# Three-layer graph network with signed neighbour sums and gated updates

A Trainium2 kernel in raw Bass, and a series of changes to it. Each change is traced through the code, then its result is given.

At N = 4096 and D = 64 the kernel walks the adjacency matrix three times in NB = 8 blocks of NS = 16 steps, two 128-row chunks per step. Pass 0 transposes the blocks on TensorE, copies them to SBUF and spills them to DRAM; passes 1 and 2 read them back, and TensorE accumulates neighbour sums in PSUM. In pass 2 VectorE builds 0/1 masks of the chunks, reads the matrix diagonal that TensorE widens into bank `WIDE`, subtracts each node's own term in `save3`, and shares the softmax and gate arithmetic of `tail3_step` with ScalarE one block behind the sums. `below` selects a form with extra sums for negative entries; without it the tail uses banks 4 to 7 as `G4` and banks 0 and 1 as `U4`. Counting semaphores order the engines, and `dve.drain()` orders VectorE against itself.

## The inputs

The reference program's inputs, by name, type and shape:

~~~text
x: float32 [4096, 64]
adj: float32 [4096, 4096]
L0_gnn_t: float32 [1]
L1_gnn_weight: float32 [64, 64]
L2_gnn_W: float32 [64, 64]
L2_gnn_b: float32 [64]
L3_gnn_W_gat: float32 [64, 64]
L3_gnn_a_gat: float32 [128, 1]
L3_gnn_w_ih_e: float32 [192, 128]
L3_gnn_w_hh_e: float32 [192, 64]
L3_gnn_b_ih_e: float32 [192]
L3_gnn_b_hh_e: float32 [192]
L3_gnn_w_ih_n: float32 [192, 64]
L3_gnn_w_hh_n: float32 [192, 64]
L3_gnn_b_ih_n: float32 [192]
L3_gnn_b_hh_n: float32 [192]
~~~

## The kernel

This version passes the check below.

~~~python
from contextlib import ExitStack
import numpy as np
import concourse.bass as bass
from concourse import mybir
F32 = mybir.dt.float32
F32R = mybir.dt.float32r
BF16 = mybir.dt.bfloat16
ALU = mybir.AluOpType
ACT = mybir.ActivationFunctionType
AX_X = mybir.AxisListType.X
P = 128
EPS = 1e-5
F_CONST, B_CONST, R_CONST = 1.0, 0.1, 0.01
ALPHA = 0.2
NEG_INF = -9000000000000000.0
ABSENT = -3.0e38
def gnn_stack(nc, x, adj, bd1, w2s, b2, wgat_t2, a2, wih_n_t, b_in, we1, we2, haug, out):
    N, D = x.shape
    RT = N // P
    IT = 4
    BLK = IT * P
    NB = N // BLK
    NQ = 4
    QC = N // NQ
    NT = N // P
    NS = NT // 2
    SQ = NS // NQ
    G3 = 3 * D
    EV = G3 + 2
    GT = 4
    NG = NT // GT
    NSLOT = 4
    turned_dram = nc.dram_tensor("turned_adj", (NB, NG, P, GT * BLK), F32, kind="Internal").ap()
    turned_chunks = turned_dram.rearrange("b (q g) p n -> b q p g n", q=NQ)
    adj_blocks = adj.rearrange("(b t p) j -> b p t j", t=IT, p=P)
    x_rows = x.rearrange("(t p) d -> p t d", p=P)
    out_rows = out.rearrange("(b t p) d -> b p t d", t=IT, p=P)
    with ExitStack() as ctx:
        def sb(name, shape, dt=F32):
            return ctx.enter_context(nc.sbuf_tensor(name, shape, dt))
        def sem(name):
            return ctx.enter_context(nc.semaphore(name))
        PS = ctx.enter_context(nc.psum_tensor("PS", [P, 8, 512], F32))
        TURN, ACC_A, ACC_P, ACC_M, ACC_N, TAIL, TAIL2 = 0, 2, 3, 4, 5, 6, 7
        G4 = PS[:, 4:8, :]
        U4 = PS[:, 0:2, 0:2 * G3].rearrange("p b (h g) -> p b h g", h=2)
        G1, U1 = PS[:, 6:7, :], PS[:, 0, :]
        WIDE = 1
        nat = sb("nat", [P, NQ, IT, QC])
        chunk = nat[:].rearrange("p q t (k n) -> p q (t k) n", n=BLK)
        spill = sb("spill", [P, NSLOT * GT * BLK])
        groups = spill[:].rearrange("p (g k n) -> p g k n", g=NSLOT, k=GT)
        H3T = spill[0:D, 0:N]
        low = spill[:, N:N + 4 * BLK].rearrange("p (k n) -> p k n", k=4)
        own = spill[:, N + 4 * BLK:N + 8 * BLK].rearrange("p (k n) -> p k n", k=4)
        pos = sb("pos", [P, 8, BLK], F32R)
        neg = sb("neg", [P, 4, BLK], F32R)
        X = sb("X", [P, RT, D])
        H_buf = sb("H_buf", [P, RT * 2 * D])
        H01 = H_buf[:].rearrange("p (t d) -> p t d", t=RT)
        H3 = H_buf[:, 0:RT * D].rearrange("p (t d) -> p t d", t=RT)
        RH, PN, NN, OO = (H_buf[:, RT * D + k * 2 * IT * D:RT * D + (k + 1) * 2 * IT * D]
                          .rearrange("p (k t d) -> p k t d", k=2, t=IT) for k in range(4))
        H2 = sb("H2", [P, RT, D])
        H3HL = sb("H3HL", [P, RT, 2 * D], F32R)
        hT = sb("hT", [D + 2, BLK])
        saved = sb("saved", [P, 4, BLK])
        diag_sq = sb("diag_sq", [P, IT, P])
        ident = sb("ident", [P, P])
        ones = sb("ones", [P, D])
        dN = sb("dN", [P, RT])
        b2_sb = sb("b2_sb", [P, D])
        b_in_sb = sb("b_in_sb", [P, D])
        bd1_sb = sb("bd1_sb", [P, 2 * D])
        w2s_sb = sb("w2s_sb", [P, D])
        wg_sb = sb("wg_sb", [D, 2 * D])
        a2_sb = sb("a2_sb", [D, 2])
        wn_sb = sb("wn_sb", [D, G3])
        we1_sb = sb("we1_sb", [P, EV])
        we2_sb = sb("we2_sb", [P, EV])
        haug_sb = sb("haug_sb", [D + 2, 512])
        v2_sb = sb("v2_sb", [P, G3])
        eps_sb = sb("eps_sb", [P, 1])
        LG = 8
        xc = sb("xc", [P, LG, D])
        sq = sb("sq", [P, LG, D])
        st = sb("st", [P, 5, LG])
        hrow = sb("hrow", [P, IT, D])
        wrow = sb("wrow", [P, IT, D])
        sgn_blk = sb("sgn_blk", [P, IT, NQ])
        pos_blk = sb("pos_blk", [P, IT, NQ])
        sgn_n = sb("sgn_n", [P, RT])
        pos_n = sb("pos_n", [P, RT])
        junk_a = sb("junk_a", [P, QC], BF16)
        junk_v = sb("junk_v", [P, QC], BF16)
        dsign = sb("dsign", [P, 2, RT])
        cnt = sb("cnt", [P, RT, 3])
        pen = sb("pen", [P, RT, 2])
        below_p = sb("below_p", [P, 1])
        any_below = sb("any_below", [1, 1], mybir.dt.int32)
        V = sb("V", [P, IT, 3])
        E = sb("E", [P, IT, 3])
        sm = sb("sm", [P, 4, IT])
        row_term = sb("row_term", [P, 2, IT])
        pr = sb("pr", [P, IT, 2])
        T1 = sb("T1", [P, IT, G3])
        TH = sb("TH", [P, 2, IT, 2 * D])
        x_loaded = [sem(f"x_loaded{i}") for i in range(RT // LG)]
        bd1_loaded = sem("bd1_loaded")
        w_loaded = sem("w_loaded")
        nat_loaded = [sem(f"nat_loaded{i}") for i in range(NQ)]
        ident_made = sem("ident_made")
        consts_made = sem("consts_made")
        prod_made = sem("prod_made")
        prod_saved = sem("prod_saved")
        turned = sem("turned")
        spilled = [sem(f"spilled{i}") for i in range(NSLOT)]
        step_used = sem("step_used")
        even_out = sem("even_out")
        odd_out = sem("odd_out")
        signs_done = sem("signs_done")
        above_done = sem("above_done")
        counts_taken = sem("counts_taken")
        masked = sem("masked")
        acc_full = sem("acc_full")
        acc_saved = sem("acc_saved")
        sums_a = sem("sums_a")
        var_ready = sem("var_ready")
        std_ready = sem("std_ready")
        h_ready = sem("h_ready")
        tail_ready = sem("tail_ready")
        rows_ready = sem("rows_ready")
        hT_made = sem("hT_made")
        hT_saved = sem("hT_saved")
        hT_block = sem("hT_block")
        diag_made = sem("diag_made")
        diag_wide = sem("diag_wide")
        v_ready = sem("v_ready")
        e_ready = sem("e_ready")
        p_ready = sem("p_ready")
        t_ready = sem("t_ready")
        g_ready = sem("g_ready")
        r_ready = sem("r_ready")
        pn_ready = sem("pn_ready")
        n_ready = sem("n_ready")
        out_ready = sem("out_ready")
        stored = sem("stored")
        below_counted = sem("below_counted")
        below_summed = sem("below_summed")
        any_below_ready = sem("any_below_ready")
        block = ctx.enter_context(nc.Block())
        def over_blocks(eng, body, last_apart):
            body(0, True, False)
            with eng.Fori(1, NB - 1 if last_apart else NB) as b:
                body(b, False, False)
            if last_apart:
                body(NB - 1, False, True)
        def either_way(eng, pass3):
            eng.wait_ge(any_below_ready, 1)
            some = eng.value_load(any_below[0:1, 0:1], min_val=0, max_val=1)
            with eng.If(some != 0):
                pass3(True)
            with eng.Else():
                pass3(False)
        def sums_saved(b, below):
            return 2 * NB + b * (4 if below else 2)
        def group_free(eng, b, g):
            if not (isinstance(b, int) and b == 0 and g < NSLOT):
                eng.wait_ge(spilled[g % NSLOT], 16 * (b * (NG // NSLOT) + g // NSLOT))
        def all_spilled(eng):
            for k in range(NSLOT):
                eng.wait_ge(spilled[k], 16 * (NG // NSLOT) * NB)
        @block.sync
        def _(sp):
            for g in range(RT // LG):
                sp.dma_start(X[:, g * LG:(g + 1) * LG, :], x_rows[:, g * LG:(g + 1) * LG, :]).then_inc(x_loaded[g], 16)
            sp.dma_start(bd1_sb[:], bd1).then_inc(bd1_loaded, 16)
            def load_adj(b, q):
                sp.dma_start(nat[:, q, :, :], adj_blocks[b, :, :, q * QC:(q + 1) * QC]).then_inc(nat_loaded[q], 16)
            def spill_group(b, g):
                sp.wait_ge(even_out, b * NS + (g + 1) * GT // 2)
                sp.wait_ge(odd_out, b * NS + (g + 1) * GT // 2)
                sp.dma_start(turned_dram[b, g], spill[:, (g % NSLOT) * GT * BLK:(g % NSLOT + 1) * GT * BLK])\
                  .then_inc(spilled[g % NSLOT], 16)
            def load_turned(b, q):
                sp.dma_start(chunk[:, q, :, :].rearrange("p (g k) n -> p g (k n)", k=GT),
                             turned_chunks[b, q]).then_inc(nat_loaded[q], 16)
            for q in range(NQ):
                load_adj(0, q)
            with sp.Fori(1, NB) as b:
                for q in range(NQ):
                    spill_group(b - 1, 2 * q)
                    spill_group(b - 1, 2 * q + 1)
                    sp.wait_ge(turned, (b - 1) * NT + (q + 1) * 2 * SQ + 4)
                    load_adj(b, q)
            for g in range(NG):
                spill_group(NB - 1, g)
            for k in range(NSLOT):
                sp.wait_ge(spilled[k], 16 * (NG // NSLOT) * (NB - 1))
            sp.wait_ge(turned, NB * NT)
            sp.wait_ge(signs_done, NB * NQ * IT)
            sp.wait_ge(above_done, NB * NQ * IT)
            for q in range(NQ):
                load_turned(0, q)
            all_spilled(sp)
            for p in (1, 2):
                if p == 2:
                    for q in range(NQ):
                        sp.wait_ge(step_used, (NB - 1) * NS + (q + 1) * SQ)
                        load_turned(0, q)
                with sp.Fori(1, NB) as b:
                    for q in range(NQ):
                        sp.wait_ge(step_used, ((p - 1) * NB + b - 1) * NS + (q + 1) * SQ)
                        load_turned(b, q)
        @block.gpsimd
        def _(pool):
            nc.gpsimd.memset(ident[:], 0.0)
            pool.drain()
            nc.gpsimd.affine_select(out=ident[:], in_=ident[:], compare_op=ALU.not_equal, fill=1.0, base=0,
                                    pattern=[[-1, P]], channel_multiplier=1).then_inc(ident_made, 1)
            with nc.allow_non_contiguous_dma(reason="the diagonal"):
                loads = [(w2s_sb, w2s), (wg_sb, wgat_t2), (a2_sb, a2), (wn_sb, wih_n_t),
                         (we1_sb, we1), (we2_sb, we2), (haug_sb, haug),
                         (b2_sb, b2.to_broadcast([P, D])), (b_in_sb, b_in.to_broadcast([P, D]))]
                for dst, src in loads:
                    pool.dma_start(dst[:, 0:src.shape[1]], src).then_inc(w_loaded, 16)
                diag = bass.AP(tensor=adj.tensor, offset=adj.offset, ap=[[N + 1, P], [P * (N + 1), RT], [1, 1]])
                pool.dma_start(dN[:].rearrange("p (t o) -> p t o", o=1), diag).then_inc(w_loaded, 16)
            with pool.Fori(0, NB) as b:
                pool.wait_ge(out_ready, b * IT + IT)
                pool.dma_start(out_rows[b], X[:, bass.ds(b * IT, IT), :]).then_inc(stored, 16)
            pool.wait_ge(stored, 16 * NB)
        N_LOADS = 10
        @block.tensor
        def _(pe):
            def turn(b, s):
                if s % SQ == 0:
                    pe.wait_ge(nat_loaded[(s // SQ) % NQ], 16 * (b + s // NS + 1))
                for c in (2 * s, 2 * s + 1):
                    q, k = (c // (2 * SQ)) % NQ, c % (2 * SQ)
                    for it in range(IT):
                        ins = pe.transpose(PS[:, TURN + c % 2, it * P:(it + 1) * P],
                                           nat[:, q, it, k * P:(k + 1) * P], ident[:])
                    ins.then_inc(turned, 1)
            def products(p, b, s, below):
                cs = (2 * s, 2 * s + 1)
                for c in cs:
                    A = groups[:, (c // GT) % NSLOT, c % GT, :] if p == 0 else chunk[:, c // (2 * SQ), c % (2 * SQ), :]
                    if p == 0:
                        ins = pe.matmul(PS[:, ACC_A, :], H01[:, c, :], A, start=c == 0, stop=c == NT - 1)
                    else:
                        half = slice(D * (c % 2), D * (c % 2) + D)
                        ins = pe.matmul(PS[half, ACC_A, :], (H2, H3)[p - 1][:, c, :], A, start=c < 2, stop=c >= NT - 2)
                if p == 2:
                    if s == NS - 1:
                        ins.then_inc(sums_a, 1)
                    for c in cs if below else ():
                        half = slice(D * (c % 2), D * (c % 2) + D)
                        pe.matmul(PS[half, ACC_N, :], H3[:, c, :], low[:, c % 4, :], start=c < 2, stop=c >= NT - 2)
                    if s == 0 and not (isinstance(b, int) and b == 0):
                        pe.wait_ge(acc_saved, sums_saved(b, below))
                    for c in cs:
                        ins = pe.matmul(PS[:, ACC_P, :], H3HL[:, c, :], pos[:, c % 8, :], start=c == 0, stop=c == NT - 1)
                    for c in cs if below else ():
                        ins = pe.matmul(PS[:, ACC_M, :], H3HL[:, c, :], neg[:, c % 4, :], start=c == 0, stop=c == NT - 1)
                if p > 0:
                    ins.then_inc(step_used, 1)
                elif s == NS - 1:
                    ins.then_inc(acc_full, 1)
            def tail12(p, b):
                pe.wait_ge(acc_saved, p * NB + b + 1)
                for it in range(IT):
                    rows = saved[:, 0, it * P:(it + 1) * P]
                    w, n = ((bd1_sb, 2 * D), (w2s_sb, D))[p]
                    ins = pe.matmul(PS[:, TAIL, it * n:(it + 1) * n], rows, w[:], start=True, stop=True)
                ins.then_inc(tail_ready, 1)
            def turn_h3(b):
                for it in range(IT):
                    ins = pe.transpose(PS[0:D, TAIL2, it * P:(it + 1) * P], hrow[:, it, :], ident[:])
                ins.then_inc(hT_made, 1)
            def tail3(b, it, below):
                cols = slice(it * P, (it + 1) * P)
                if it == 0:
                    pe.wait_ge(acc_saved, sums_saved(b + 1, below))
                    pe.wait_ge(hT_block, b + 1)
                elif below:
                    pe.wait_ge(pn_ready, b * IT + it)
                G = G1[:, 0, :] if below else G4[:, it, :]
                U = U1[:, 0:G3] if below else U4[:, it // 2, it % 2, :]
                pe.matmul(G, hT[:, cols], haug_sb[:], start=True, stop=False, skip_group_check=True)
                pe.matmul(G[:, D:D + EV], saved[:, 1, cols], we1_sb[:], start=False, stop=not below, skip_group_check=True)
                if below:
                    pe.matmul(G[:, D:D + EV], saved[:, 2, cols], we2_sb[:], start=False, stop=True, skip_group_check=True)
                    pe.matmul(U1[:, G3:2 * G3], saved[:, 3, cols], v2_sb[:], start=True, stop=True)
                ins = pe.matmul(U, saved[:, 0, cols], v2_sb[:], start=True, stop=True)
                if below or it == IT - 1:
                    ins.then_inc(tail_ready, 1)
            def widen_diag(b, below):
                pe.wait_ge(diag_made, b + 1)
                if not (isinstance(b, int) and b == 0):
                    pe.wait_ge(pn_ready, b * (IT if below else 1))
                pe.matmul(PS[0:D, WIDE, :], ones[:], diag_sq[:].rearrange("p t q -> p (t q)"),
                          start=True, stop=True).then_inc(diag_wide, 1)
            def pass_block(p, below=False):
                def body(b, first, last):
                    for s in range(NS):
                        if p == 0:
                            pe.wait_ge(even_out, b * NS + s + 1)
                            pe.wait_ge(odd_out, b * NS + s + 1)
                            if not (last and s == NS - 1):
                                turn(b, s + 1)
                        elif s % SQ == 0:
                            pe.wait_ge(nat_loaded[s // SQ], 16 * (p * NB + b + 1))
                        if s == 0 and not first:
                            pe.wait_ge(acc_saved, p * NB + b if p < 2 else sums_saved(b - 1, below) + (2 if below else 1))
                        if first and p == 0 and (2 * s) % LG == 0:
                            pe.wait_ge(h_ready, 2 * s // LG + 1)
                        if first and p > 0 and s == 0:
                            pe.wait_ge(rows_ready, p * NB)
                        if p == 2:
                            pe.wait_ge(masked, b * NS + s + 1)
                        if not first and p == 1 and s == 8:
                            pe.wait_ge(rows_ready, NB + b)
                        products(p, b, s, below)
                        if not first and p < 2 and s == 2:
                            tail12(p, b - 1)
                        if not first and p == 1 and s == 8:
                            turn_h3(b - 1)
                        if not first and p == 2 and s in ((1, 4, 7, 10) if below else (1, 2, 3, 4)):
                            tail3(b - 1, (s - 1) // (3 if below else 1), below)
                        if p == 2 and s == NS - 2:
                            widen_diag(b, below)
                return body
            pe.wait_ge(ident_made, 1)
            pe.wait_ge(consts_made, 1)
            turn(0, 0)
            pe.wait_ge(bd1_loaded, 16)
            over_blocks(pe, pass_block(0), True)
            pe.wait_ge(w_loaded, 16 * N_LOADS)
            pe.matmul(PS[:, TAIL2, 0:2], wg_sb[:], a2_sb[:], start=True, stop=True)
            pe.matmul(PS[:, TAIL2, 2:2 + G3], wg_sb[:], wn_sb[:], start=True, stop=True).then_inc(prod_made, 1)
            tail12(0, NB - 1)
            pe.wait_ge(below_counted, 1)
            pe.matmul(PS[0:1, TAIL2, 0:1], below_p[:], ones[:, 0:1], start=True, stop=True).then_inc(below_summed, 1)
            over_blocks(pe, pass_block(1), False)
            tail12(1, NB - 1)
            pe.wait_ge(rows_ready, 2 * NB)
            turn_h3(NB - 1)
            pe.wait_ge(hT_saved, NB)
            def pass3(below):
                over_blocks(pe, pass_block(2, below), False)
                for it in range(IT):
                    tail3(NB - 1, it, below)
            either_way(pe, pass3)
        @block.scalar
        def _(act):
            def out_even(b, s):
                g, k = divmod(2 * s, GT)
                act.wait_ge(turned, b * NT + 2 * s + 1)
                if k == 0:
                    group_free(act, b, g)
                nc.scalar.copy(groups[:, g % NSLOT, k, :], PS[:, TURN, :]).then_inc(even_out, 1)
            def count_signs(b, s, first):
                q, it = s // SQ, s % SQ
                act.drain()
                if s == 0 and not first:
                    act.wait_ge(counts_taken, b)
                nc.scalar.activation(junk_a[:], nat[:, q, it, :], ACT.Sign,
                                     accum_out=sgn_blk[:, it, q:q + 1]).then_inc(signs_done, 1)
            def save(p, b):
                act.wait_ge(*((acc_full, b + 1) if p == 0 else (step_used, (b + 1) * NS)))
                nc.scalar.copy(saved[:, 0, :], PS[:, ACC_A, :]).then_inc(acc_saved, 1)
            def deviations(n_before, tiles):
                act.wait_ge(var_ready, n_before + 1)
                nc.scalar.activation(st[:, 3, 0:tiles], st[:, 2, 0:tiles], ACT.Sqrt, bias=eps_sb[:],
                                     scale=1.0 / D).then_inc(std_ready, 1)
            def save_h3t(b):
                act.wait_ge(hT_made, b + 1)
                nc.scalar.copy(H3T[:, bass.ds(b * BLK, BLK)], PS[0:D, TAIL2, :]).then_inc(hT_saved, 1)
            def fetch_hT(b):
                nc.scalar.copy(hT[0:D, :], H3T[:, bass.ds(b * BLK, BLK)]).then_inc(hT_block, 1)
            def a1(u, G, n):
                act.wait_ge(v_ready, u + 1)
                nc.scalar.activation(E[:, 0:n, :], V[:, 0:n, :], ACT.Exp)
                nc.scalar.activation(TH[:, 0, 0:n, :], G[:, :, D:3 * D], ACT.Tanh, scale=0.5).then_inc(e_ready, 1)
            def a2_(u, U, n):
                act.wait_ge(p_ready, u + 1)
                for k in range(n):
                    src = U[:, 0:G3] if n == 1 else U[:, k // 2, k % 2, :]
                    ins = nc.scalar.activation(T1[:, k, :], src, ACT.Copy, scale=pr[:, k, 0:1])
                ins.then_inc(t_ready, 1)
            def a3(u, n):
                act.wait_ge(g_ready, u + 1)
                nc.scalar.activation(TH[:, 1, 0:n, :], T1[:, 0:n, 0:2 * D], ACT.Tanh, scale=0.5).then_inc(r_ready, 1)
            def a4(u, n):
                act.wait_ge(pn_ready, u + 1)
                nc.scalar.activation(NN[:, :, 0:n, :], PN[:, :, 0:n, :], ACT.Tanh).then_inc(n_ready, 1)
            def tail3_step(b, s, below):
                if below:
                    t, k = divmod(s - 2, 3)
                    if not 0 <= t < IT:
                        return
                    u, G, U, n = b * IT + t, G1, U1, 1
                else:
                    if s not in (6, 8, 10):
                        return
                    k, u, G, U, n = (s - 6) // 2, b, G4, U4, IT
                if k == 0:
                    a1(u, G, n)
                if k == 1:
                    a2_(u, U, n)
                    a3(u, n)
                if k == 2:
                    a4(u, n)
            def pass_block(p, below=False):
                def body(b, first, last):
                    for s in range(NS):
                        if p == 0:
                            out_even(b, s)
                        if not first and s == 0 and p < 2:
                            save(p, b - 1)
                        if p == 0 and first and s // SQ + 1 < RT // LG and s % 2 == 0:
                            deviations(2 * (s // SQ + 1) + s % SQ // 2, LG)
                        if p == 0:
                            count_signs(b, s, first)
                        if not first and p < 2 and s == 5:
                            deviations(2 * (RT // LG) + p * NB + b - 1, IT)
                        if not first and p == 1 and s == 10:
                            save_h3t(b - 1)
                        if p == 2:
                            if not first:
                                tail3_step(b - 1, s, below)
                            if s == NS - 2:
                                fetch_hT(b)
                return body
            act.wait_ge(consts_made, 1)
            for n in range(2):
                deviations(n, LG)
            over_blocks(act, pass_block(0), True)
            save(0, NB - 1)
            deviations(2 * (RT // LG) + NB - 1, IT)
            all_spilled(act)
            over_blocks(act, pass_block(1), False)
            save(1, NB - 1)
            deviations(2 * (RT // LG) + 2 * NB - 1, IT)
            save_h3t(NB - 1)
            act.drain()
            def pass3(below):
                over_blocks(act, pass_block(2, below), False)
                for s in range(NS):
                    tail3_step(NB - 1, s, below)
            either_way(act, pass3)
        @block.vector
        def _(dve):
            def wide(col, n):
                return col.rearrange("p (t o) -> p t o", o=1).to_broadcast([P, n, D])
            def norm_a(src, tiles):
                dve.tensor_reduce(st[:, 0, 0:tiles], src, AX_X, ALU.add)
                dve.drain()
                dve.tensor_scalar(st[:, 1, 0:tiles], st[:, 0, 0:tiles], 1.0 / D, None, ALU.mult)
                dve.drain()
                dve.tensor_tensor(xc[:, 0:tiles, :], src, wide(st[:, 1, 0:tiles], tiles), ALU.subtract)
                dve.drain()
                dve.tensor_tensor(sq[:, 0:tiles, :], xc[:, 0:tiles, :], xc[:, 0:tiles, :], ALU.mult)
                dve.drain()
                dve.tensor_reduce(st[:, 2, 0:tiles], sq[:, 0:tiles, :], AX_X, ALU.add).then_inc(var_ready, 1)
            def norm_b(dst, tiles, n_before):
                dve.wait_ge(std_ready, n_before + 1)
                dve.reciprocal(st[:, 4, 0:tiles], st[:, 3, 0:tiles])
                dve.drain()
                return dve.scalar_tensor_tensor(dst, xc[:, 0:tiles, :], 0.0, wide(st[:, 4, 0:tiles], tiles),
                                                ALU.max, ALU.mult)
            def out_odd(b, s):
                g, k = divmod(2 * s + 1, GT)
                dve.wait_ge(turned, b * NT + 2 * s + 2)
                if k == 1:
                    group_free(dve, b, g)
                dve.tensor_copy(groups[:, g % NSLOT, k, :], PS[:, TURN + 1, :]).then_inc(odd_out, 1)
            def count_above(b, s):
                q, it = s // SQ, s % SQ
                dve.drain()
                dve.tensor_scalar(junk_v[:], nat[:, q, it, :], 0.0, None, ALU.is_gt, ALU.add,
                                  accum_out=pos_blk[:, it, q:q + 1]).then_inc(above_done, 1)
            def take_counts(b):
                dve.drain()
                dve.wait_ge(signs_done, (b + 1) * NQ * IT)
                dve.tensor_reduce(sgn_n[:, bass.ds(b * IT, IT)], sgn_blk[:], AX_X, ALU.add)
                dve.tensor_reduce(pos_n[:, bass.ds(b * IT, IT)], pos_blk[:], AX_X, ALU.add).then_inc(counts_taken, 1)
            def tail1_a(b):
                t = bass.ds(b * IT, IT)
                dve.wait_ge(tail_ready, b + 1)
                Q = PS[:, TAIL, :].rearrange("p (t n) -> p t n", t=IT)
                dve.tensor_tensor(wrow[:], Q[:, :, 0:D], H01[:, t, 0:D], ALU.mult)
                dve.tensor_tensor(X[:, t, :], X[:, t, :], Q[:, :, D:2 * D], ALU.add)
                dve.drain()
                dve.tensor_reduce(row_term[:, 0, :], wrow[:], AX_X, ALU.add)
                dve.drain()
                dve.tensor_scalar(row_term[:, 1, :], row_term[:, 0, :], -R_CONST, F_CONST, ALU.mult, ALU.add)
                dve.drain()
                dve.tensor_tensor(X[:, t, :], X[:, t, :], wide(row_term[:, 1, :], IT), ALU.add)
                dve.drain()
                norm_a(X[:, t, :], IT)
            def tail1_b(b):
                norm_b(H2[:, bass.ds(b * IT, IT), :], IT, 2 * (RT // LG) + b).then_inc(rows_ready, 1)
            def tail2_a(b):
                t = bass.ds(b * IT, IT)
                dve.wait_ge(tail_ready, NB + b + 1)
                Q = PS[:, TAIL, 0:IT * D].rearrange("p (t n) -> p t n", t=IT)
                dve.tensor_tensor(X[:, t, :], X[:, t, :], b2_sb[:].rearrange("p (o d) -> p o d", o=1).to_broadcast([P, IT, D]), ALU.add)
                dve.drain()
                dve.tensor_tensor(X[:, t, :], X[:, t, :], Q, ALU.add)
                dve.drain()
                norm_a(X[:, t, :], IT)
            def tail2_b(b):
                t = bass.ds(b * IT, IT)
                norm_b(hrow[:], IT, 2 * (RT // LG) + NB + b)
                dve.drain()
                dve.tensor_copy(H3[:, t, :], hrow[:])
                dve.tensor_copy(H3HL[:, t, 0:D], hrow[:])
                dve.drain()
                dve.tensor_tensor(H3HL[:, t, D:2 * D], hrow[:], H3HL[:, t, 0:D].bitcast(F32), ALU.subtract).then_inc(rows_ready, 1)
            def mask(b, s, below):
                b, s = b + s // NS, s % NS
                if s % SQ == 0:
                    dve.wait_ge(nat_loaded[s // SQ], 16 * (2 * NB + b + 1))
                dve.wait_ge(step_used, NB * NS + b * NS + s + 1 - (2 if below else 4))
                cs = (2 * s, 2 * s + 1)
                for c in cs:
                    A = chunk[:, c // (2 * SQ), c % (2 * SQ), :]
                    ins = dve.tensor_scalar(pos[:, c % 8, :], A, 0.0, None, ALU.is_gt)
                for c in cs if below else ():
                    A = chunk[:, c // (2 * SQ), c % (2 * SQ), :]
                    dve.tensor_scalar(neg[:, c % 4, :], A, 0.0, None, ALU.is_lt)
                    dve.tensor_scalar(low[:, c % 4, :], A, 0.0, None, ALU.min)
                if below:
                    dve.drain()
                for c in cs if below else ():
                    A = chunk[:, c // (2 * SQ), c % (2 * SQ), :]
                    ins = dve.tensor_scalar(A, A, 0.0, None, ALU.max)
                ins.then_inc(masked, 1)
            def make_diag(b):
                dve.tensor_tensor(diag_sq[:], ident[:].rearrange("p (o q) -> p o q", o=1).to_broadcast([P, IT, P]),
                                  dN[:, bass.ds(b * IT, IT)].rearrange("p (t o) -> p t o", o=1).to_broadcast([P, IT, P]),
                                  ALU.mult).then_inc(diag_made, 1)
            def own_terms(b, below):
                dve.wait_ge(diag_wide, b + 1)
                dve.wait_ge(hT_block, b + 1)
                W = PS[0:D, WIDE, :]
                for k, op in ((0, ALU.max), (1, ALU.is_gt), (2, ALU.is_lt), (3, ALU.min))[:4 if below else 2]:
                    dve.scalar_tensor_tensor(own[0:D, k, :], W, 0.0, hT[0:D, :], op, ALU.mult)
            def save3(b, below):
                dve.drain()
                dve.wait_ge(sums_a, b + 1)
                for n, (k, bank) in enumerate(((0, ACC_A), (3, ACC_N), (1, ACC_P), (2, ACC_M)) if below
                                              else ((0, ACC_A), (1, ACC_P))):
                    if n == 1:
                        dve.wait_ge(step_used, (NB + b + 1) * NS)
                    dve.tensor_tensor(saved[:, k, :], PS[:, bank, :], own[:, k, :], ALU.subtract).then_inc(acc_saved, 1)
            def last_dim(ap, n, w):
                return ap.rearrange("p (t o) -> p t o", o=1).to_broadcast([P, n, w])
            def d1(u, t, G, n):
                dve.wait_ge(tail_ready, 2 * NB + u + 1)
                ev = G[:, :, 4 * D:4 * D + 2]
                dve.tensor_scalar(V[:, 0:n, 0:2], ev, ALPHA, None, ALU.mult)
                dve.drain()
                dve.tensor_tensor(V[:, 0:n, 0:2], V[:, 0:n, 0:2], ev, ALU.max)
                dve.drain()
                dve.tensor_tensor(V[:, 0:n, 0:2], V[:, 0:n, 0:2], pen[:, t, :], ALU.add)
                dve.memset(V[:, 0:n, 2:3], NEG_INF)
                dve.drain()
                dve.tensor_reduce(sm[:, 0, 0:n], V[:, 0:n, :], AX_X, ALU.max)
                dve.drain()
                dve.tensor_tensor(V[:, 0:n, :], V[:, 0:n, :], last_dim(sm[:, 0, 0:n], n, 3), ALU.subtract).then_inc(v_ready, 1)
            def d2(u, t, n):
                dve.wait_ge(e_ready, u + 1)
                dve.tensor_tensor(V[:, 0:n, :], E[:, 0:n, :], cnt[:, t, :], ALU.mult)
                dve.drain()
                dve.tensor_reduce(sm[:, 1, 0:n], V[:, 0:n, :], AX_X, ALU.add)
                dve.drain()
                dve.reciprocal(sm[:, 2, 0:n], sm[:, 1, 0:n])
                dve.drain()
                dve.tensor_tensor(pr[:, 0:n, :], E[:, 0:n, 0:2], last_dim(sm[:, 2, 0:n], n, 2), ALU.mult).then_inc(p_ready, 1)
            def d3(u, G, n, below):
                dve.wait_ge(t_ready, u + 1)
                if below:
                    dve.scalar_tensor_tensor(T1[:, 0, :], U1[:, G3:2 * G3], pr[:, 0, 1:2], T1[:, 0, :], ALU.mult, ALU.add)
                    dve.drain()
                dve.tensor_tensor(T1[:, 0:n, 0:2 * D], T1[:, 0:n, 0:2 * D], G[:, :, 6 * D:8 * D], ALU.add).then_inc(g_ready, 1)
                dve.tensor_tensor(T1[:, 0:n, 2 * D:G3], T1[:, 0:n, 2 * D:G3],
                                  b_in_sb[:].rearrange("p (o d) -> p o d", o=1).to_broadcast([P, n, D]), ALU.add)
            def d4(u, G, n):
                dve.wait_ge(r_ready, u + 1)
                for k, hn in ((0, G[:, :, 0:D]), (1, G[:, :, 5 * D:6 * D])):
                    dve.scalar_tensor_tensor(RH[:, k, 0:n, :], TH[:, k, 0:n, 0:D], 1.0, hn, ALU.add, ALU.mult)
                dve.drain()
                dve.scalar_tensor_tensor(PN[:, 1, 0:n, :], RH[:, 1, 0:n, :], 0.5, T1[:, 0:n, 2 * D:G3], ALU.mult, ALU.add)
                dve.scalar_tensor_tensor(PN[:, 0, 0:n, :], RH[:, 0, 0:n, :], 0.5, G[:, :, 3 * D:4 * D], ALU.mult, ALU.add)\
                    .then_inc(pn_ready, 1)
            def d5(u, t, n):
                dve.wait_ge(n_ready, u + 1)
                for k in range(2):
                    dve.tensor_tensor(OO[:, k, 0:n, :], H3[:, t, :], NN[:, k, 0:n, :], ALU.subtract)
                dve.drain()
                for k in range(2):
                    dve.scalar_tensor_tensor(OO[:, k, 0:n, :], TH[:, k, 0:n, D:2 * D], 1.0, OO[:, k, 0:n, :], ALU.add, ALU.mult)
                dve.drain()
                for k in range(2):
                    dve.scalar_tensor_tensor(OO[:, k, 0:n, :], OO[:, k, 0:n, :], 0.5, NN[:, k, 0:n, :], ALU.mult, ALU.add)
                dve.drain()
                dve.tensor_tensor(RH[:, 0, 0:n, :], OO[:, 0, 0:n, :], OO[:, 1, 0:n, :], ALU.add)
                dve.drain()
                dve.tensor_tensor(RH[:, 1, 0:n, :], RH[:, 0, 0:n, :], last_dim(dN[:, t], n, D), ALU.mult)
                dve.drain()
                dve.tensor_tensor(X[:, t, :], X[:, t, :], RH[:, 1, 0:n, :], ALU.add).then_inc(out_ready, n)
            def tail3_step(b, s, below):
                if below:
                    it, k = divmod(s - 2, 3)
                    if not 0 <= it < IT:
                        return
                    u, t, G, n = b * IT + it, bass.ds(b * IT + it, 1), G1, 1
                else:
                    if s not in (6, 8, 10):
                        return
                    k, u, t, G, n = (s - 6) // 2, b, bass.ds(b * IT, IT), G4, IT
                if k == 0:
                    d1(u, t, G, n)
                if k == 1:
                    d2(u, t, n)
                    d3(u, G, n, below)
                if k == 2:
                    d4(u, G, n)
                    d5(u, t, n)
            def pass_block(p, below=False):
                def body(b, first, last):
                    for s in range(NS):
                        if p == 0:
                            out_odd(b, s)
                        if p == 0 and first and (g := s // SQ + 1) < RT // LG:
                            if s % SQ == 0:
                                first_norm(g)
                            if s % SQ == 2:
                                second_norm(g)
                        if p == 0:
                            count_above(b, s)
                            if s == NS - 1:
                                take_counts(b)
                        if p < 2 and not first and s == 3:
                            (tail1_a, tail2_a)[p](b - 1)
                        if p < 2 and not first and s == 6:
                            (tail1_b, tail2_b)[p](b - 1)
                        if p == 2:
                            if s == 0 and not first:
                                save3(b - 1, below)
                            ahead = 0 if below else 2
                            if first and s == 0:
                                for k in range(ahead):
                                    mask(b, k, below)
                            if not (last and s + ahead >= NS):
                                mask(b, s + ahead, below)
                            if not first:
                                tail3_step(b - 1, s, below)
                            if s == NS - 3:
                                make_diag(b)
                            if s == NS - 1:
                                own_terms(b, below)
                return body
            def first_norm(g):
                t = slice(g * LG, (g + 1) * LG)
                dve.wait_ge(x_loaded[g], 16)
                norm_a(X[:, t, :], LG)
                norm_b(H01[:, t, 0:D], LG, 2 * g)
                dve.drain()
                dve.scalar_tensor_tensor(X[:, t, :], H01[:, t, 0:D], -B_CONST, X[:, t, :], ALU.mult, ALU.add)
            def second_norm(g):
                t = slice(g * LG, (g + 1) * LG)
                dve.drain()
                norm_a(X[:, t, :], LG)
                norm_b(H01[:, t, D:2 * D], LG, 2 * g + 1).then_inc(h_ready, 1)
            def take_products():
                dve.wait_ge(w_loaded, 16 * N_LOADS)
                dve.wait_ge(prod_made, 1)
                for w, k in ((we1_sb, 0), (we2_sb, 1)):
                    dve.tensor_copy(w[:, G3:G3 + 1], PS[:, TAIL2, k:k + 1])
                    dve.tensor_copy(w[:, G3 + 1:EV], PS[:, TAIL2, 1 - k:2 - k])
                dve.tensor_copy(v2_sb[:], PS[:, TAIL2, 2:2 + G3])
            def count_rows():
                dve.drain()
                dve.tensor_scalar(dsign[:, 0, :], dN[:], 0.0, None, ALU.is_gt)
                dve.tensor_scalar(dsign[:, 1, :], dN[:], 0.0, None, ALU.is_lt)
                dve.tensor_tensor(sgn_n[:], pos_n[:], sgn_n[:], ALU.subtract)
                dve.drain()
                dve.tensor_reduce(below_p[:], sgn_n[:], AX_X, ALU.add).then_inc(below_counted, 1)
                dve.tensor_tensor(cnt[:, :, 0], pos_n[:], dsign[:, 0, :], ALU.subtract)
                dve.tensor_tensor(cnt[:, :, 1], sgn_n[:], dsign[:, 1, :], ALU.subtract)
                dve.drain()
                dve.tensor_tensor(sgn_n[:], cnt[:, :, 0], cnt[:, :, 1], ALU.add)
                dve.tensor_scalar(pen[:], cnt[:, :, 0:2], 0.0, ABSENT, ALU.is_equal, ALU.mult)
                dve.drain()
                dve.tensor_scalar(cnt[:, :, 2], sgn_n[:], -1.0, float(N), ALU.mult, ALU.add)
                dve.wait_ge(below_summed, 1)
                dve.tensor_scalar(any_below[:], PS[0:1, TAIL2, 0:1], 0.0, None, ALU.not_equal).then_inc(any_below_ready, 1)
            dve.memset(eps_sb[:], EPS)
            dve.memset(ones[:], 1.0)
            dve.memset(hT[:], 1.0)
            dve.memset(V[:], NEG_INF).then_inc(consts_made, 1)
            first_norm(0)
            second_norm(0)
            over_blocks(dve, pass_block(0), True)
            tail1_a(NB - 1)
            tail1_b(NB - 1)
            take_products()
            count_rows()
            over_blocks(dve, pass_block(1), False)
            tail2_a(NB - 1)
            tail2_b(NB - 1)
            all_spilled(dve)
            dve.memset(own, 0.0)
            def pass3(below):
                over_blocks(dve, pass_block(2, below), True)
                save3(NB - 1, below)
                for s in range(NS):
                    tail3_step(NB - 1, s, below)
            either_way(dve, pass3)
def kernel(**inputs):
    import concourse.bacc as bacc
    from concourse.bass_utils import run_bass_kernel_spmd
    a = {k: np.asarray(v) for k, v in inputs.items()}
    D = a["x"].shape[1]
    f32 = np.float32
    bd1 = np.zeros((2 * D, 2 * D), f32)
    bd1[:D, :D] = np.eye(D, dtype=f32)
    bd1[D:, D:] = a["L1_gnn_weight"]
    twice = lambda w: np.concatenate([w, w], axis=0)
    wih_e = a["L3_gnn_w_ih_e"]
    haug = np.zeros((D + 2, 8 * D), f32)
    for base, k, cols in ((0, "e", "rzn"), (5 * D, "n", "rz")):
        whh, bih, bhh = a[f"L3_gnn_w_hh_{k}"], a[f"L3_gnn_b_ih_{k}"], a[f"L3_gnn_b_hh_{k}"]
        haug[:D, base:base + D] = whh[2 * D:].T
        haug[D + 1, base:base + D] = bhh[2 * D:]
        haug[:D, base + D:base + 3 * D] = whh[:2 * D].T
        haug[D, base + D:base + 3 * D] = bih[:2 * D]
        haug[D + 1, base + D:base + 3 * D] = bhh[:2 * D]
        if "n" in cols:
            haug[D, base + 3 * D:base + 4 * D] = bih[2 * D:]
    arrays = {
        "x": a["x"], "adj": a["adj"], "bd1": bd1, "w2s": twice(a["L2_gnn_W"]),
        "b2": a["L2_gnn_b"].reshape(1, D),
        "wgat_t2": np.concatenate([a["L3_gnn_W_gat"].T, a["L3_gnn_W_gat"].T], axis=1),
        "a2": np.concatenate([a["L3_gnn_a_gat"][:D], a["L3_gnn_a_gat"][D:]], axis=1),
        "wih_n_t": a["L3_gnn_w_ih_n"].T,
        "b_in": a["L3_gnn_b_ih_n"][2 * D:].reshape(1, D),
        "we1": twice(wih_e[:, :D].T), "we2": twice(wih_e[:, D:].T), "haug": haug,
    }
    nc = bacc.Bacc("TRN2", target_bir_lowering=False, num_devices=1)
    args, maps = [], {}
    for name, v in arrays.items():
        v = np.ascontiguousarray(v)
        maps[f"in_{name}"] = v
        args.append(nc.dram_tensor(f"in_{name}", v.shape, mybir.dt.from_np(v.dtype), kind="ExternalInput").ap())
    out = nc.dram_tensor("out", a["x"].shape, F32, kind="ExternalOutput").ap()
    gnn_stack(nc, *args, out)
    r = run_bass_kernel_spmd(nc, [maps], core_ids=[0])
    return r.results[0]["out"]
~~~

## The check

Each version is built for the chip and then run in the instruction-level simulator with its race detector on. The run must end, and the outputs must be finite and agree with the reference within bounds. A version can fail by a data race (a PSUM bank conflict among them), a semaphore race, a deadlock, NaN or inf, wrong values, a read of memory that it has not written, or a refusal by the build. The simulator fills memory that was never written with NaN and refuses most reads of bytes that still belong to an earlier tile.

## Change 1, to the kernel above

~~~diff
--- before.py
+++ after.py
@@ -295,10 +295,8 @@
                 ins = pe.matmul(U, saved[:, 0, cols], v2_sb[:], start=True, stop=True)
                 if below or it == IT - 1:
                     ins.then_inc(tail_ready, 1)
-            def widen_diag(b, below):
+            def widen_diag(b):
                 pe.wait_ge(diag_made, b + 1)
-                if not (isinstance(b, int) and b == 0):
-                    pe.wait_ge(pn_ready, b * (IT if below else 1))
                 pe.matmul(PS[0:D, WIDE, :], ones[:], diag_sq[:].rearrange("p t q -> p (t q)"),
                           start=True, stop=True).then_inc(diag_wide, 1)
             def pass_block(p, below=False):
@@ -311,6 +309,8 @@
                                 turn(b, s + 1)
                         elif s % SQ == 0:
                             pe.wait_ge(nat_loaded[s // SQ], 16 * (p * NB + b + 1))
+                        if p == 2 and s == 0:
+                            widen_diag(b)
                         if s == 0 and not first:
                             pe.wait_ge(acc_saved, p * NB + b if p < 2 else sums_saved(b - 1, below) + (2 if below else 1))
                         if first and p == 0 and (2 * s) % LG == 0:
@@ -328,8 +328,6 @@
                             turn_h3(b - 1)
                         if not first and p == 2 and s in ((1, 4, 7, 10) if below else (1, 2, 3, 4)):
                             tail3(b - 1, (s - 1) // (3 if below else 1), below)
-                        if p == 2 and s == NS - 2:
-                            widen_diag(b, below)
                 return body
             pe.wait_ge(ident_made, 1)
             pe.wait_ge(consts_made, 1)
@@ -430,7 +428,7 @@
                         if p == 2:
                             if not first:
                                 tail3_step(b - 1, s, below)
-                            if s == NS - 2:
+                            if s == (NS - 2 if below else 9):
                                 fetch_hT(b)
                 return body
             act.wait_ge(consts_made, 1)
@@ -543,11 +541,11 @@
                                   dN[:, bass.ds(b * IT, IT)].rearrange("p (t o) -> p t o", o=1).to_broadcast([P, IT, P]),
                                   ALU.mult).then_inc(diag_made, 1)
             def own_terms(b, below):
+                dve.drain()
                 dve.wait_ge(diag_wide, b + 1)
-                dve.wait_ge(hT_block, b + 1)
                 W = PS[0:D, WIDE, :]
                 for k, op in ((0, ALU.max), (1, ALU.is_gt), (2, ALU.is_lt), (3, ALU.min))[:4 if below else 2]:
-                    dve.scalar_tensor_tensor(own[0:D, k, :], W, 0.0, hT[0:D, :], op, ALU.mult)
+                    dve.scalar_tensor_tensor(own[0:D, k, :], W, 0.0, H3T[:, bass.ds(b * BLK, BLK)], op, ALU.mult)
             def save3(b, below):
                 dve.drain()
                 dve.wait_ge(sums_a, b + 1)
@@ -603,11 +601,12 @@
                 dve.drain()
                 for k in range(2):
                     dve.scalar_tensor_tensor(OO[:, k, 0:n, :], TH[:, k, 0:n, D:2 * D], 1.0, OO[:, k, 0:n, :], ALU.add, ALU.mult)
-                dve.drain()
-                for k in range(2):
-                    dve.scalar_tensor_tensor(OO[:, k, 0:n, :], OO[:, k, 0:n, :], 0.5, NN[:, k, 0:n, :], ALU.mult, ALU.add)
-                dve.drain()
-                dve.tensor_tensor(RH[:, 0, 0:n, :], OO[:, 0, 0:n, :], OO[:, 1, 0:n, :], ALU.add)
+            def d6(t, n):
+                dve.drain()
+                dve.tensor_tensor(OO[:, 0, 0:n, :], OO[:, 0, 0:n, :], OO[:, 1, 0:n, :], ALU.add)
+                dve.tensor_tensor(NN[:, 0, 0:n, :], NN[:, 0, 0:n, :], NN[:, 1, 0:n, :], ALU.add)
+                dve.drain()
+                dve.scalar_tensor_tensor(RH[:, 0, 0:n, :], OO[:, 0, 0:n, :], 0.5, NN[:, 0, 0:n, :], ALU.mult, ALU.add)
                 dve.drain()
                 dve.tensor_tensor(RH[:, 1, 0:n, :], RH[:, 0, 0:n, :], last_dim(dN[:, t], n, D), ALU.mult)
                 dve.drain()
@@ -619,7 +618,7 @@
                         return
                     u, t, G, n = b * IT + it, bass.ds(b * IT + it, 1), G1, 1
                 else:
-                    if s not in (6, 8, 10):
+                    if s not in (6, 8, 10, 12, 14):
                         return
                     k, u, t, G, n = (s - 6) // 2, b, bass.ds(b * IT, IT), G4, IT
                 if k == 0:
@@ -629,7 +628,10 @@
                     d3(u, G, n, below)
                 if k == 2:
                     d4(u, G, n)
+                if k == (2 if below else 3):
                     d5(u, t, n)
+                if k == (2 if below else 4):
+                    d6(t, n)
             def pass_block(p, below=False):
                 def body(b, first, last):
                     for s in range(NS):
@@ -655,14 +657,14 @@
                             if first and s == 0:
                                 for k in range(ahead):
                                     mask(b, k, below)
+                            if s == 1:
+                                own_terms(b, below)
                             if not (last and s + ahead >= NS):
                                 mask(b, s + ahead, below)
                             if not first:
                                 tail3_step(b - 1, s, below)
-                            if s == NS - 3:
-                                make_diag(b)
-                            if s == NS - 1:
-                                own_terms(b, below)
+                            if s == 5 and not last:
+                                make_diag(b + 1)
                 return body
             def first_norm(g):
                 t = slice(g * LG, (g + 1) * LG)
@@ -715,6 +717,8 @@
             tail2_b(NB - 1)
             all_spilled(dve)
             dve.memset(own, 0.0)
+            make_diag(0)
+            dve.wait_ge(hT_saved, NB)
             def pass3(below):
                 over_blocks(dve, pass_block(2, below), True)
                 save3(NB - 1, below)
~~~

The change runs `widen_diag` and `own_terms` early in each block, reads `H3T` in `own_terms`, makes the diagonal one block ahead, moves `fetch_hT` and splits `d5`. Two things are to be checked: whether the accesses to PSUM bank 1 as `WIDE` and as `U4` are ordered, and whether `fetch_hT` at step 9 overwrites `hT` only after `tail3` has read it.

When `below` is false, `tail3` puts row tiles 2 and 3 of `U4` in bank 1, at TensorE steps 3 and 4; otherwise `U1` is bank 0. VectorE calls `own_terms(b)` at step 1, ahead of `mask(b, 3)`. TensorE's step 3 waits for `masked` at 16b + 4, which `mask(b, 3)` gives. The Trainium skill's PSUM page says that VectorE's queue is strict FIFO and that such an increment fires on instruction completion; the mask's instructions stand behind those of `own_terms`, so the `WIDE` reads are over. Next, `a2_` reads `U4` at step 8, `d3` waits for its `t_ready`, and `mask(b, 15)` follows at step 13. TensorE needs that count, 16b + 16, at step 15, ahead of `widen_diag(b + 1)`. Both directions are ordered.

ScalarE's `a1` at step 6 waits for `v_ready`. `d1` gives it after `tail_ready`, which `tail3` raises on row tile 3. So `fetch_hT(b)` at step 9 follows every read of `hT`. With `below`, that `a1` is step 11 and the copy step 14.

`own_terms` rewrites `own` one step after `save3` reads it; its `dve.drain()` separates the two.

Verdict: it passes the check.

Result: the version passed the check.

## Change 2, on top of change 1

~~~diff
--- before.py
+++ after.py
@@ -295,8 +295,10 @@
                 ins = pe.matmul(U, saved[:, 0, cols], v2_sb[:], start=True, stop=True)
                 if below or it == IT - 1:
                     ins.then_inc(tail_ready, 1)
-            def widen_diag(b):
+            def widen_diag(b, below):
                 pe.wait_ge(diag_made, b + 1)
+                if not below and not (isinstance(b, int) and b == 0):
+                    pe.wait_ge(t_ready, b)
                 pe.matmul(PS[0:D, WIDE, :], ones[:], diag_sq[:].rearrange("p t q -> p (t q)"),
                           start=True, stop=True).then_inc(diag_wide, 1)
             def pass_block(p, below=False):
@@ -309,8 +311,6 @@
                                 turn(b, s + 1)
                         elif s % SQ == 0:
                             pe.wait_ge(nat_loaded[s // SQ], 16 * (p * NB + b + 1))
-                        if p == 2 and s == 0:
-                            widen_diag(b)
                         if s == 0 and not first:
                             pe.wait_ge(acc_saved, p * NB + b if p < 2 else sums_saved(b - 1, below) + (2 if below else 1))
                         if first and p == 0 and (2 * s) % LG == 0:
@@ -328,6 +328,8 @@
                             turn_h3(b - 1)
                         if not first and p == 2 and s in ((1, 4, 7, 10) if below else (1, 2, 3, 4)):
                             tail3(b - 1, (s - 1) // (3 if below else 1), below)
+                        if p == 2 and s == 11:
+                            widen_diag(b, below)
                 return body
             pe.wait_ge(ident_made, 1)
             pe.wait_ge(consts_made, 1)
@@ -541,11 +543,11 @@
                                   dN[:, bass.ds(b * IT, IT)].rearrange("p (t o) -> p t o", o=1).to_broadcast([P, IT, P]),
                                   ALU.mult).then_inc(diag_made, 1)
             def own_terms(b, below):
-                dve.drain()
                 dve.wait_ge(diag_wide, b + 1)
+                dve.wait_ge(hT_block, b + 1)
                 W = PS[0:D, WIDE, :]
                 for k, op in ((0, ALU.max), (1, ALU.is_gt), (2, ALU.is_lt), (3, ALU.min))[:4 if below else 2]:
-                    dve.scalar_tensor_tensor(own[0:D, k, :], W, 0.0, H3T[:, bass.ds(b * BLK, BLK)], op, ALU.mult)
+                    dve.scalar_tensor_tensor(own[0:D, k, :], W, 0.0, hT[0:D, :], op, ALU.mult)
             def save3(b, below):
                 dve.drain()
                 dve.wait_ge(sums_a, b + 1)
@@ -657,14 +659,14 @@
                             if first and s == 0:
                                 for k in range(ahead):
                                     mask(b, k, below)
-                            if s == 1:
-                                own_terms(b, below)
                             if not (last and s + ahead >= NS):
                                 mask(b, s + ahead, below)
                             if not first:
                                 tail3_step(b - 1, s, below)
-                            if s == 5 and not last:
-                                make_diag(b + 1)
+                            if s == 5:
+                                make_diag(b)
+                            if s == (NS - 1 if below else 13):
+                                own_terms(b, below)
                 return body
             def first_norm(g):
                 t = slice(g * LG, (g + 1) * LG)
@@ -717,8 +719,6 @@
             tail2_b(NB - 1)
             all_spilled(dve)
             dve.memset(own, 0.0)
-            make_diag(0)
-            dve.wait_ge(hT_saved, NB)
             def pass3(below):
                 over_blocks(dve, pass_block(2, below), True)
                 save3(NB - 1, below)
~~~

The change moves `make_diag(b)` to step 5, `widen_diag` to step 11 with a `t_ready` wait, and `own_terms` to step 13 or `NS - 1`, reading `hT` again. Two things are to be checked: whether `t_ready` at `b` covers the earlier `U4` reads in bank 1, and whether `diag_wide` and `hT_block` can arrive without later VectorE work.

When `below` is false, `a2_` runs once per block, and its last copy, k = 3, carries `.then_inc(t_ready, 1)`. In block b TensorE writes `U4` tiles 2 and 3 at steps 3 and 4, and ScalarE reads them at step 8 in `a2_` with u = b - 1, bringing `t_ready` to b. `pe.wait_ge(t_ready, b)` at step 11 asks for that count, so the bank 1 reads precede `widen_diag(b)`. With `below`, `U1` is bank 0 and needs no such wait.

Without `below`, `own_terms` waits at step 13. TensorE's step 11 needs `masked` at 16b + 12, from `mask(b, 11)` at VectorE step 9; `diag_made` from step 5; and `t_ready`, which rests on `d2` at step 8. `fetch_hT` at ScalarE step 9 rests on `d1`, `d2` and `d3`, at steps 6 and 8.

With `below`, `mask(b, 11)` is step 11, and ScalarE's `a4` ahead of its step 14 copy rests on `d4` at step 13. `own_terms` waits at step 15. Everything either wait needs is issued before it.

Verdict: it passes the check.

Result: the version passed the check.

## Change 3, to the kernel above

~~~diff
--- before.py
+++ after.py
@@ -659,10 +659,8 @@
                                 mask(b, s + ahead, below)
                             if not first:
                                 tail3_step(b - 1, s, below)
-                            if s == NS - 3:
-                                make_diag(b)
-                            if s == NS - 1:
-                                own_terms(b, below)
+                            if s == 5 and not last:
+                                make_diag(b + 1)
                 return body
             def first_norm(g):
                 t = slice(g * LG, (g + 1) * LG)
@@ -715,6 +713,8 @@
             tail2_b(NB - 1)
             all_spilled(dve)
             dve.memset(own, 0.0)
+            make_diag(0)
+            dve.wait_ge(hT_saved, NB)
             def pass3(below):
                 over_blocks(dve, pass_block(2, below), True)
                 save3(NB - 1, below)
~~~

The change takes the `make_diag(b)` and `own_terms` calls out of the VectorE body, calls `make_diag(b + 1)` at step 5, and adds `make_diag(0)` and a `hT_saved` wait before the pass. Two things are to be checked: whether `own` holds block `b`'s diagonal terms when `save3` subtracts it, and whether `diag_sq` still holds block `b` when `widen_diag(b)` reads it.

`dve.memset(own, 0.0)` fills `own` before the pass, and the diff removes the call of `own_terms`, whose `scalar_tensor_tensor` wrote the diagonal terms there. `save3` still forms `saved[:, k, :]` as a PSUM bank minus `own[:, k, :]`, so it subtracts 0.0. For a row with `dN` > 0, the `ACC_A` sum keeps `dN` times the row's own features and the `ACC_P` sum keeps those features once. `count_rows` still takes the row out of its count through `dsign`, so sums and counts disagree. `d5` multiplies the result by `dN[:, t]` and adds it to `X`, so such rows carry the error to `out`.

`make_diag(b + 1)` runs at VectorE step 5. `widen_diag(b)` runs at TensorE step 14, after `masked` reaches 16b + 15, which `mask(b, 14)` gives at step 12, or 14 with `below`. By then `diag_sq` holds block b + 1, for b below 7. This second fault alters no output, because the removed `own_terms` was what read `WIDE`. The unsubtracted own terms make the values wrong.

Verdict: it gives wrong values.

Result: the version gave wrong values.

~~~text
output 0 (4096, 64): relative error 4.909e-02 (under 2e-2 is asked for); farthest at (1107, 28): 2.5054049491882324 for 4.867519855499268
~~~

## Change 4, on top of change 2

~~~diff
--- before.py
+++ after.py
@@ -663,9 +663,9 @@
                                 mask(b, s + ahead, below)
                             if not first:
                                 tail3_step(b - 1, s, below)
-                            if s == 5:
+                            if s == NS - 3:
                                 make_diag(b)
-                            if s == (NS - 1 if below else 13):
+                            if s == NS - 1:
                                 own_terms(b, below)
                 return body
             def first_norm(g):
~~~

The change moves `make_diag` to step `NS - 3` and `own_terms` to step `NS - 1` in both forms of the pass, with `widen_diag` staying at step 11. Two things are to be checked: whether VectorE reaches `make_diag` using only the `step_used` counts given before `widen_diag` waits, and whether `own_terms` reads `WIDE` before `tail3(b)` writes that bank.

At TensorE step 11, `products` comes before `widen_diag`, so `step_used` reaches 128 + 16b + 12 before the wait for `diag_made`. VectorE calls `make_diag(b)` at step 13, after that step's `mask`. Without `below` this is `mask(b, 15)`, which waits for 128 + 16b + 16 - 4, that is 128 + 16b + 12. With `below` it is `mask(b, 13)`, which waits for 128 + 16b + 14 - 2, the same number. The `tail3_step` work up to step 13 needs `tail_ready` from TensorE step 4, or step 10 with `below`, and replies from ScalarE. So VectorE reaches `make_diag` while TensorE waits, and TensorE goes on.

`own_terms(b)` reads `WIDE` at step 15. `save3(b)` comes after it, starts with `dve.drain()`, and without `below` adds two to `acc_saved`. `tail3(b)` at `it == 0` waits for `sums_saved(b + 1, below)`, 16 + 2(b + 1), which takes both. Its bank 1 matmuls, row tiles 2 and 3, come after that wait. With `below`, `tail3` writes banks 0 and 6 and leaves bank 1 alone.

Verdict: it passes the check.

Result: the version passed the check.

## Change 5, on top of change 2

~~~diff
--- before.py
+++ after.py
@@ -328,7 +328,7 @@
                             turn_h3(b - 1)
                         if not first and p == 2 and s in ((1, 4, 7, 10) if below else (1, 2, 3, 4)):
                             tail3(b - 1, (s - 1) // (3 if below else 1), below)
-                        if p == 2 and s == 11:
+                        if p == 2 and s == NS - 2:
                             widen_diag(b, below)
                 return body
             pe.wait_ge(ident_made, 1)
~~~

The change moves the `widen_diag` call on TensorE from step 11 to step `NS - 2`. Two things are to be checked: whether the `masked` counts given before `own_terms` waits on `diag_wide` let TensorE reach the new step in both forms, and whether `own_terms` finishes reading `WIDE` before `tail3(b)` writes `U4` in that bank.

TensorE's step 14 asks for `masked` at 16b + 15. Without `below`, VectorE issues `mask(b, 14)` at step 12, and at step 13 `mask(b, 15)` stands before `own_terms`. That last mask waits for `step_used` at 128 + 16b + 12, which TensorE's step 11 gives. With `below`, `mask(b, 15)` at step 15 also stands before `own_terms`, and waits for 128 + 16b + 14, given by step 13. In both forms 16b + 16 increments precede the wait on `diag_wide`. The remaining waits of `widen_diag` are `diag_made`, given at VectorE step 5, and without `below` `t_ready` at b, which follows `d2` at step 8. TensorE reaches the matmul.

The `WIDE` reads of `own_terms(b)` are followed by `save3(b)`, which opens with `dve.drain()` and then raises `acc_saved`. `tail3(b)` runs in the next block, or after the loop for block 7, and its first row tile waits for `sums_saved(b + 1, below)`. Row tiles 2 and 3, which write `U4` in bank 1, follow. With `below`, `U1` lies in bank 0.

Verdict: it passes the check.

Result: the version passed the check.

## Change 6, on top of change 1

~~~diff
--- before.py
+++ after.py
@@ -618,7 +618,7 @@
                         return
                     u, t, G, n = b * IT + it, bass.ds(b * IT + it, 1), G1, 1
                 else:
-                    if s not in (6, 8, 10, 12, 14):
+                    if s not in (6, 8, 10):
                         return
                     k, u, t, G, n = (s - 6) // 2, b, bass.ds(b * IT, IT), G4, IT
                 if k == 0:
~~~

The change limits the steps at which VectorE's `tail3_step` acts, when `below` is false, to 6, 8 and 10. Two things are to be checked: whether every value of `k` that the function tests is still reached, so that `d5` and `d6` run for each block, and whether `out_ready` still reaches the counts that the GpSimd stores wait for.

For `below` false, `tail3_step` sets `k` to `(s - 6) // 2`, so steps 6, 8 and 10 give 0, 1 and 2. The version it starts from calls `d5` under `if k == (2 if below else 3):` and `d6` under `if k == (2 if below else 4):`. The values 3 and 4 came from steps 12 and 14, which now return early. The loop after `save3(NB - 1, below)` goes through the same filter, so neither function is called for any block. With `below`, `divmod(s - 2, 3)` still gives k = 2; the loss belongs to `pass3(False)`, taken when no entry is negative.

The increment of `out_ready` by `n`, 4 here, is on the last line of `d6`. GpSimd's first trip waits for `b * IT + IT` = 4, and the count stays at 0. `n_ready` is waited for in `d5` only, so TensorE, ScalarE, VectorE and SyncE run through their steps without it. VectorE then has no `d6` left to issue, GpSimd cannot pass its first wait, and the block cannot end: a deadlock.

Verdict: it deadlocks.

Result: the version deadlocked.

~~~text
DeadlockException: Deadlock detected!
simulate(): machine quiescent with 5 timeline(s) still parked — deadlock:
  The program has branches, so an instruction said to be still to come may never run.
  Core 0: PL is stuck at I-4577 (FusedRegOps, just before kernel.py:231): out_ready (Sem147) is 0 and must be >= 4. DVE I-3269 (TensorTensor, kernel.py:613) would have added 1, but DVE has gone past it and it hasn't run.
  Core 0: PE is stuck at I-4544 (EventSemaphore, just after kernel.py:295): barrier_Pool_Activation_PE_DVE_SP_release (Sem97) is 0 and must be >= 1. PL I-4551 (EventSemaphore) would add 4, but comes 7 instructions after I-4577, where PL is stuck.
[cut]
~~~
